# A change to a kernel

A Trainium2 kernel in Tile for eight cores. Each change is traced through the code before it is run; then its result is given, and at the end why.

## The inputs

From the reference program:

~~~python
kernel_name = 'mk_conv_seq_d1_conv_nchw256_8f67ee'
_drawn_inputs = setup_float32
def setup_float32(seed: int = 0):
    np.random.seed(seed)
    _w = jnp.asarray
    def _rec_inputs():
        import jax
        import jax.numpy as jnp
        _gk = jax.random.key(0)
        x = 7.22e-05 + 1 * jax.random.normal(jax.random.fold_in(_gk, 1), (32, 256, 32, 32), jnp.float32)
        return x
    x = _rec_inputs()
    def _L0_conv_setup():
        import jax, jax.numpy as jnp
        import numpy as np
        GROUPS = 8
        EPS = 1e-05
        def _group_norm(x, w, b):
            B, C, H, W = x.shape
            xr = x.reshape(B, GROUPS, C // GROUPS, H, W)
            mean = xr.mean(axis=(2, 3, 4), keepdims=True)
            var = xr.var(axis=(2, 3, 4), keepdims=True)
            h = (xr - mean) * jax.lax.rsqrt(var + EPS)
            h = h.reshape(B, C, H, W)
            return h * w[None, :, None, None] + b[None, :, None, None]
        key = jax.random.key(0)
        ks = jax.random.split(key, 4)
        B, C, H, W = (32, 256, 32, 32)
        x = jax.random.normal(ks[0], (B, C, H, W), dtype=jnp.float32)
        norm_w = jnp.ones((C,), dtype=jnp.float32)
        norm_b = jnp.zeros((C,), dtype=jnp.float32)
        qkv_w = jax.random.normal(ks[1], (3 * C, C), dtype=jnp.float32) * (1.0 / np.sqrt(C))
        qkv_b = jnp.zeros((3 * C,), dtype=jnp.float32)
        proj_w = jax.random.normal(ks[2], (C, C), dtype=jnp.float32) * (1.0 / np.sqrt(C))
        proj_b = jnp.zeros((C,), dtype=jnp.float32)
        return {'x': x, 'norm_w': norm_w, 'norm_b': norm_b, 'qkv_w': qkv_w, 'qkv_b': qkv_b, 'proj_w': proj_w, 'proj_b': proj_b}
    _L0_conv_all = _L0_conv_setup()
    _L0_conv_in = {k: v for k, v in _L0_conv_all.items() if k in ('norm_w', 'norm_b', 'qkv_w', 'qkv_b', 'proj_w', 'proj_b', )}
    del _L0_conv_all
    return {
        "x": x,
        "L0_conv_norm_w": _L0_conv_in["norm_w"],
        "L0_conv_norm_b": _L0_conv_in["norm_b"],
        "L0_conv_qkv_w": _L0_conv_in["qkv_w"],
        "L0_conv_qkv_b": _L0_conv_in["qkv_b"],
        "L0_conv_proj_w": _L0_conv_in["proj_w"],
        "L0_conv_proj_b": _L0_conv_in["proj_b"],
    }
def setup_float32(seed=0):
    import zlib
    import numpy as np
    out = dict(_drawn_inputs(seed))
    spreads = {'L0_conv_norm_w': (1.0, 0.2),
     'L0_conv_norm_b': (0.0, 0.1),
     'L0_conv_qkv_b': (0.0, 0.1),
     'L0_conv_proj_b': (0.0, 0.1)}
    factors = {}
    for name, (base, spread) in spreads.items():
        noise = np.random.default_rng([zlib.crc32(name.encode()), seed]).standard_normal(out[name].shape)
        drawn = base * np.exp(spread * noise) if base else spread * noise
        out[name] = jnp.asarray(drawn.astype(out[name].dtype))
    for name, factor in factors.items():
        out[name] = (out[name] * factor).astype(out[name].dtype)
    return out
def setup_inputs():
    return {k: jnp.asarray(v).astype(jnp.bfloat16) for k, v in setup_float32(0).items()}
~~~

## The kernel

This version passes the check below.

~~~python
import itertools
from concourse import mybir
from concourse import bass
from concourse.libnrt import PhysicalAddress, get_dma_mask_from_physical, logical_to_physical_core_id
from concourse.masks import make_identity
BF = mybir.dt.bfloat16
F32 = mybir.dt.float32
ALU = mybir.AluOpType
ACTF = mybir.ActivationFunctionType
ENG = mybir.EngineType
NB = 4
BLOCKS = [(b, q, 512) for b in range(NB - 1) for q in (0, 512)]
BLOCKS += [(NB - 1, q, 256) for q in range(0, 1024, 256)]
NCH = len(BLOCKS)
LN_SAFE = 40.0
def input_shard_spec():
    return {}
def target_of(arm):
    rank = arm.logical % 8
    pa = PhysicalAddress.from_phys(
        logical_to_physical_core_id(arm.logical - rank, arm.node_id_4), node_id=arm.node_id_4
    )
    return rank, pa
def kernel(tc, ins, outs):
    nc = tc.nc
    x = ins["x"].rearrange("b c h w -> b c (h w)")
    out = outs[0].rearrange("b c h w -> b c (h w)")
    with (
        tc.sbuf_pool(name="big", bufs=1) as big,
        tc.sbuf_pool(name="work", bufs=2) as work,
        tc.psum_pool(name="ps", bufs=2) as ps,
        tc.manual_schedule(engines={ENG.PE, ENG.Activation, ENG.DVE, ENG.Pool, ENG.SP}),
    ):
        land = [big.tile([128, 2, 7, nq], BF, name=f"land{n}") for n, (_, _, nq) in enumerate(BLOCKS)]
        xt = [big.tile([128, 2, 1024], BF, name=f"xt{b}") for b in range(NB)]
        wqkv = big.tile([128, 6, 256], BF, name="wqkv")
        wp = big.tile([128, 2, 256], BF, name="wp")
        vrow = big.tile([14, 128], BF, name="vrow")
        nc.scalar.preload_act_table_set("natural_log_exp_and_others")
        for arm in tc.SwitchCoreId([ENG.SP, ENG.Activation], n=128):
            src = x[arm.logical % 8 * NB].rearrange("(h p) n -> p h n", p=128)
            nc.sync.dma_start(out=xt[0][:, 0:1], in_=src[:, 0:1])
            nc.scalar.dma_start(out=xt[0][:, 1:2], in_=src[:, 1:2])
        nc.scalar.dma_start(out=wqkv[:], in_=ins["L0_conv_qkv_w"].rearrange("(t p) c -> p t c", p=128))
        nc.scalar.dma_start(out=wp[:], in_=ins["L0_conv_proj_w"].rearrange("(t p) c -> p t c", p=128))
        r0 = 0
        for nm, n in (("L0_conv_norm_w", 2), ("L0_conv_norm_b", 2), ("L0_conv_qkv_b", 6), ("L0_conv_proj_b", 2)):
            nc.sync.dma_start(out=vrow[r0:r0 + n, :], in_=ins[nm].rearrange("(t p) -> t p", p=128))
            r0 += n
        warm = big.tile([128, 512], BF, name="warm")
        nc.vector.memset(warm[:], 0.0)
        ident = big.tile([128, 128], BF, name="ident")
        make_identity(nc, ident[:])
        G = big.tile([128, 128], F32, name="G")
        nc.vector.memset(G[:], 0.0)
        for g in range(4):
            nc.vector.memset(G[32 * g:32 * g + 32, 32 * g:32 * g + 32], 1.0 / 32)
        ones = big.tile([128, 128], BF, name="ones")
        nc.gpsimd.memset(ones[:], 1.0)
        spare = work.tile([128, 8, 512], BF, name="P", tag="P")
        junk = spare[:, 0:2, :].rearrange("p a n -> p (a n)")
        mine = big.tile([128, NCH], F32, name="mine")
        flags = big.tile([128, 7, NCH], F32, name="flags")
        nc.gpsimd.memset(flags[:], 0.0)
        def mm_tile(dt=F32, n=512):
            return ps.tile([128, n], dt, name="mm", tag="mm", bufs=4)
        def sp_tile(dt=F32, n=2 * 512):
            return ps.tile([128, n], dt, name="sp", tag="sp", bufs=2)
        wps = sp_tile(F32, 512)
        def warm_up(k):
            for _ in range(k):
                nc.tensor.matmul(wps[:], lhsT=warm[:, 0:128], rhs=warm[:], start=True, stop=True)
        warm_up(9)
        M32 = big.tile([128, 2, 256], F32, name="M32")
        Mbf = big.tile([128, 2, 256], BF, name="Mbf")
        W32 = big.tile([128, 2, 256], F32, name="W32")
        Wbf = big.tile([128, 2, 256], BF, name="Wbf")
        wpT = big.tile([128, 2, 256], BF, name="wpT")
        vec = big.tile([128, 12], F32, name="vec")
        vecb = big.tile([128, 12], BF, name="vecb")
        cst = big.tile([128, 4], F32, name="cst")
        vt = [big.tile([128, 8, 256], BF, name=f"vt{i}") for i in range(2)]
        state = [dict() for _ in range(NB)]
        late = []
        def flush():
            todo = sorted(late, key=lambda t: t[0])
            late.clear()
            for _, f in todo:
                f()
        def stats_dve(b, h):
            s = state[b]
            if "mv" not in s:
                s["mv"] = work.tile([128, 2, 2], F32, name="mv", tag="mv")
            st = work.tile([128, 2, 6], F32, name="st", tag="st")
            ag = work.tile([128, 2], F32, name="ag", tag="ag")
            for i in range(2):
                nc.vector.bn_stats(st[:, i, :], xt[b][:, h, i * 512:(i + 1) * 512])
            nc.vector.bn_aggr(ag[:], st[:].rearrange("p a s -> p (a s)"))
            nc.vector.tensor_copy(s["mv"][:, 0, h:h + 1], ag[:, 0:1])
            nc.vector.scalar_tensor_tensor(s["mv"][:, 1, h:h + 1], ag[:, 0:1], ag[:, 0:1], ag[:, 1:2],
                                           op0=ALU.mult, op1=ALU.add)
        def stats_act(b, h):
            s = state[b]
            if "mv" not in s:
                s["mv"] = work.tile([128, 2, 2], F32, name="mv", tag="mv")
            nc.scalar.activation(junk, xt[b][:, h, :], ACTF.Identity, scale=1.0 / 1024,
                                 accum_out=s["mv"][:, 0, h:h + 1])
            nc.scalar.activation(junk, xt[b][:, h, :], ACTF.Square, scale=1.0 / 32,
                                 accum_out=s["mv"][:, 1, h:h + 1])
        def group(b):
            s = state[b]
            gps = mm_tile(F32, 4)
            nc.tensor.matmul(gps[:], lhsT=G[:], rhs=s["mv"][:].rearrange("p s h -> p (s h)"), start=True, stop=True)
            v2 = work.tile([128, 2], F32, name="v2", tag="v2")
            r = work.tile([128, 2], F32, name="r", tag="r")
            a = work.tile([128, 2], F32, name="a", tag="a")
            gm = work.tile([128, 2], F32, name="gm", tag="gm")
            mb = work.tile([128, 2], BF, name="mb", tag="mb")
            nc.vector.tensor_copy(gm[:], gps[:, 0:2])
            nc.vector.tensor_mul(v2[:], gm[:], gm[:])
            nc.vector.scalar_tensor_tensor(v2[:], gps[:, 2:4], 1e-5, v2[:], op0=ALU.add, op1=ALU.subtract)
            nc.scalar.activation(v2[:], v2[:], ACTF.Ln)
            nc.scalar.activation(r[:], v2[:], ACTF.Exp, scale=-0.5)
            nc.gpsimd.tensor_copy(mb[:], gm[:])
            nc.gpsimd.tensor_tensor(a[:], r[:], vec[:, 0:2], op=ALU.mult)
            s.update(r=r, a=a, mb=mb)
        def scale_one(b, key, src):
            s = state[b]
            s[key] = dst = work.tile([128, 2, 256], BF, name=key, tag=key)
            if key == "Mb" or b == 0:
                nc.vector.tensor_scalar_mul(dst[:, 0, :], src[:, 0, :], s["r"][:, 0:1])
                if b or key == "Wb":
                    nc.vector.tensor_scalar_mul(dst[:, 1, :], src[:, 1, :], s["r"][:, 1:2])
                else:
                    nc.scalar.activation(dst[:, 1, :], src[:, 1, :], ACTF.Identity, scale=s["r"][:, 1:2])
            else:
                for h in range(2):
                    nc.gpsimd.tensor_scalar_mul(dst[:, h, :], src[:, h, :], s["r"][:, h:h + 1])
        def offset(b, key, w, k):
            s = state[b]
            ups = mm_tile(F32, 2)
            for h in range(2):
                for c in range(2):
                    nc.tensor.matmul(ups[:, h:h + 1], lhsT=s[w][:, c, h * 128:(h + 1) * 128],
                                     rhs=s["mb"][:, c:c + 1], start=(c == 0), stop=(c == 1))
            s[key] = u = work.tile([128, 2], F32, name=key, tag=key, bufs=3)
            nc.vector.tensor_sub(u[:], cst[:, 2 * k:2 * k + 2], ups[:])
            if k == 0:
                nc.vector.tensor_mul(u[:], u[:], s["a"][:])
        def proj_t(b, q, h):
            s = state[b]
            if "t" not in s:
                s["t"] = work.tile([128, 2, 1024], BF, name="t", tag="t")
            p = mm_tile()
            for c in range(2):
                nc.tensor.matmul(p[:], lhsT=s["Mb"][:, c, h * 128:(h + 1) * 128],
                                 rhs=xt[b][:, c, q * 512:(q + 1) * 512], start=(c == 0), stop=(c == 1))
            return p
        def evac_t(b, q, h, p):
            s = state[b]
            dst = s["t"][:, h, q * 512:(q + 1) * 512]
            if h:
                nc.vector.tensor_scalar(dst, p[:], s["a"][:, h:h + 1], s["ut"][:, h:h + 1],
                                        op0=ALU.mult, op1=ALU.add)
            else:
                nc.scalar.activation(dst, p[:], ACTF.Identity, scale=s["a"][:, h:h + 1], bias=s["ut"][:, h:h + 1])
        def proj_v(b, j):
            s = state[b]
            p = mm_tile()
            for jj in range(2):
                for c in range(2):
                    nc.tensor.matmul(p[:, jj * 256:(jj + 1) * 256],
                                     lhsT=xt[b][:, c, (2 * j + jj) * 128:(2 * j + jj + 1) * 128],
                                     rhs=s["Wb"][:, c, :], start=(c == 0), stop=(c == 1))
            dst = vt[b % 2][:, 2 * j:2 * j + 2, :]
            copy = nc.vector.tensor_copy if j % 2 else nc.scalar.copy
            late.append((0, lambda: copy(dst, p[:].rearrange("p (j n) -> p j n", j=2))))
        blk = [dict() for _ in range(NCH)]
        def scores(n):
            b, q0, nq = BLOCKS[n]
            s = state[b]
            P = work.tile([128, 8, nq], BF, name="P", tag="P")
            A = work.tile([128, 2, nq], BF, name="A", tag="A")
            D = work.tile([128, nq], BF, name="D", tag="D")
            blk[n].update(P=P, D=D)
            def add(k):
                if k == 1:
                    nc.vector.tensor_add(A[:], P[:, 0:2, :], P[:, 2:4, :])
                else:
                    nc.vector.tensor_add(A[:], A[:], P[:, 2 * k:2 * k + 2, :])
                if k == 3:
                    nc.vector.tensor_add(D[:], A[:, 0, :], A[:, 1, :])
            g = 1024 // nq
            for k in range(8 // g):
                sp = sp_tile()
                for jj in range(g):
                    j = g * k + jj
                    for c in range(2):
                        nc.tensor.matmul(sp[:, jj * nq:(jj + 1) * nq], lhsT=xt[b][:, c, j * 128:(j + 1) * 128],
                                         rhs=s["t"][:, c, q0:q0 + nq], start=(c == 0), stop=(c == 1))
                flush()
                nc.scalar.activation(P[:, g * k:g * k + g, :], sp[:].rearrange("p (j n) -> p j n", j=g),
                                     ACTF.Exp, scale=1.0 / 16)
                for m in range(g * k // 2, g * (k + 1) // 2):
                    if m:
                        late.append((1, lambda m=m: add(m)))
                yield
        def attend(n, cc):
            b, q0, nq = BLOCKS[n]
            P, D = blk[n]["P"], blk[n]["D"]
            og = work.tile([128, 2, nq], BF, name="og", tag="og", bufs=3)
            rz = work.tile([128, 512], F32, name="rz", tag="rz")
            blk[n]["og"] = og
            def invert(zb):
                ln = work.tile([128, 512], F32, name="ln", tag="ln")
                nc.scalar.activation(ln[:, 0:nq], zb[:, 0:nq], ACTF.Ln)
                nc.scalar.activation(rz[:, 0:nq], ln[:, 0:nq], ACTF.Exp, scale=-1.0)
                late.append((3, lambda: nc.vector.tensor_reduce(
                    mine[:, n:n + 1], ln[:, 0:nq], axis=mybir.AxisListType.X, op=ALU.max, apply_absolute_value=True)))
            def finish(h, p):
                o = work.tile([128, 512], F32, name="o", tag="o")
                nc.vector.tensor_mul(o[:, 0:nq], p[:, 0:nq], rz[:, 0:nq])
                nc.vector.scalar_tensor_tensor(og[:, h, :], o[:, 0:nq], state[b]["uo"][:, h:h + 1],
                                               xt[b][:, h, q0:q0 + nq], op0=ALU.add, op1=ALU.add)
                ship(n, h, cc)
            for h in range(2):
                p = mm_tile()
                for jq in range(2):
                    for j in range(4 * jq, 4 * jq + 4):
                        nc.tensor.matmul(p[:, 0:nq], lhsT=vt[b % 2][:, j, h * 128:(h + 1) * 128], rhs=P[:, j, :],
                                         start=(j == 0), stop=(j == 7))
                    if h == 0 and jq == 1:
                        zb = mm_tile()
                        nc.tensor.matmul(zb[:, 0:nq], lhsT=ones[:], rhs=D[:], start=True, stop=True)
                        late.append((0, lambda zb=zb: invert(zb)))
                    if jq == 1:
                        late.append((2, lambda h=h, p=p: finish(h, p)))
                    yield
        def ship(n, h, cc):
            b, q0, nq = BLOCKS[n]
            og, sem = blk[n]["og"], cc.sems[2 * n + h]
            nc.sync.dma_start(out=out[b, h * 128:(h + 1) * 128, q0:q0 + nq], in_=og[:, h, :])
            for arm in tc.SwitchCoreId([ENG.Pool, ENG.SP], n=128):
                rank, pa = target_of(arm)
                if rank:
                    cc.remote_dma(
                        land[n][:, h, rank - 1], og[:, h, :], remote_sem=sem, pid=pa.pnc, routing_id=pa.rid,
                        dma_engine_mask=get_dma_mask_from_physical(arm.pa.phys, pa.phys),
                    )
                else:
                    if n + h == 0:
                        cc.wait_entry_barrier(synchronizes=[*(t[:] for t in land), flags[:]])
                    tot = 0
                    for r in range(1, 8):
                        src = logical_to_physical_core_id(arm.logical + r, arm.node_id_4)
                        tot += get_dma_mask_from_physical(src, arm.pa.phys).bit_count()
                    cc.wait_inc(sem, tot, acquire=[land[n][:, h]])
                    dst = out.rearrange("(r b) (h p) n -> b h p r n", b=NB, p=128)
                    nc.sync.dma_start(out=dst[b, h, :, 1:8, q0:q0 + nq], in_=land[n][:, h])
        def ship_flags(cc):
            for arm in tc.SwitchCoreId([ENG.Pool], n=128):
                rank, pa = target_of(arm)
                if rank:
                    cc.remote_dma(
                        flags[:, rank - 1], mine[:], remote_sem=cc.sems[2 * NCH], pid=pa.pnc, routing_id=pa.rid,
                        dma_engine_mask=get_dma_mask_from_physical(arm.pa.phys, pa.phys),
                    )
                else:
                    tot = 0
                    for r in range(1, 8):
                        src = logical_to_physical_core_id(arm.logical + r, arm.node_id_4)
                        tot += get_dma_mask_from_physical(src, arm.pa.phys).bit_count()
                    cc.wait_inc(cc.sems[2 * NCH], tot, acquire=[flags[:]])
        def run(*streams):
            todo = [[0, k, g] for k, g in streams]
            while todo:
                st = min(todo, key=lambda t: (t[0] + 0.5) / t[1])
                st[0] += 1
                if next(st[2], "end") == "end" or st[0] == st[1]:
                    for _ in st[2]:
                        pass
                    todo.remove(st)
        with tc.collective(replica_groups=[list(range(8))], shared_outs=[*(t[:] for t in land), flags[:]], sems=2 * NCH + 1) as cc:
            stats_act(0, 0)
            stats_dve(0, 1)
            for b in range(1, NB):
                nc.vector.memset(xt[b][:, 0:2, 0:1], 0.0)
            for arm in tc.SwitchCoreId([ENG.SP], n=128):
                for b in range(1, NB):
                    nc.sync.dma_start(out=xt[b][:], in_=x[arm.logical % 8 * NB + b].rearrange("(h p) n -> p h n", p=128))
            mps = sp_tile(F32, 512)
            for h in range(2):
                for o in range(2):
                    nc.tensor.matmul(mps[:, h * 256:(h + 1) * 256], lhsT=wqkv[:, o, h * 128:(h + 1) * 128],
                                     rhs=wqkv[:, 2 + o, :], start=(o == 0), stop=(o == 1))
            vps = mm_tile(BF, 16)
            nc.tensor.transpose(vps[:, 0:12], vrow[0:12, :], ident[0:12, 0:12])
            nc.vector.tensor_copy(vec[:], vps[:, 0:12])
            nc.gpsimd.tensor_copy(vecb[:], vec[:])
            for h in range(2):
                nc.scalar.activation(M32[:, h, :], mps[:, h * 256:(h + 1) * 256], ACTF.Identity, scale=vec[:, h:h + 1])
            group(0)
            tps = mm_tile(BF)
            for o in range(2):
                for t in range(2):
                    nc.tensor.transpose(tps[:, o * 256 + t * 128:o * 256 + (t + 1) * 128],
                                        wp[:, t, o * 128:(o + 1) * 128], ident[:])
            warm_up(3)
            nc.vector.tensor_copy(Mbf[:], mps[:, 0:512].rearrange("p (h n) -> p h n", h=2))
            scale_one(0, "Mb", M32)
            p00 = proj_t(0, 0, 0)
            p01 = proj_t(0, 0, 1)
            cps = ps.tile([128, 4], F32, name="sp", tag="sp", bufs=2)
            for h in range(2):
                hs = slice(h * 128, (h + 1) * 128)
                for o in range(2):
                    nc.tensor.matmul(cps[:, h:h + 1], lhsT=wqkv[:, 2 + o, hs], rhs=vecb[:, 4 + o:5 + o],
                                     start=(o == 0), stop=False)
                for c in range(2):
                    nc.tensor.matmul(cps[:, h:h + 1], lhsT=Mbf[:, c, hs], rhs=vecb[:, 2 + c:3 + c],
                                     start=False, stop=(c == 1))
            nc.vector.tensor_copy(cst[:, 0:2], cps[:, 0:2])
            offset(0, "ut", "Mb", 0)
            evac_t(0, 0, 0, p00)
            evac_t(0, 0, 1, p01)
            nc.vector.tensor_copy(wpT[:], tps[:].rearrange("p (h n) -> p h n", h=2))
            p10 = proj_t(0, 1, 0)
            p11 = proj_t(0, 1, 1)
            evac_t(0, 1, 0, p10)
            gw = mm_tile()
            for h in range(2):
                for o in range(2):
                    nc.tensor.matmul(gw[:, h * 256:(h + 1) * 256], lhsT=wqkv[:, 4 + o, h * 128:(h + 1) * 128],
                                     rhs=wpT[:, o, :], start=(o == 0), stop=(o == 1))
            for h in range(2):
                nc.vector.tensor_scalar_mul(W32[:, h, :], gw[:, h * 256:(h + 1) * 256], vec[:, h:h + 1])
            scale_one(0, "Wb", W32)
            evac_t(0, 1, 1, p11)
            nc.vector.tensor_copy(Wbf[:], gw[:].rearrange("p (h n) -> p h n", h=2))
            def const_v():
                cps = mm_tile(F32, 2)
                for h in range(2):
                    hs = slice(h * 128, (h + 1) * 128)
                    for o in range(2):
                        nc.tensor.matmul(cps[:, h:h + 1], lhsT=wpT[:, o, hs], rhs=vecb[:, 8 + o:9 + o],
                                         start=(o == 0), stop=False)
                    for c in range(2):
                        nc.tensor.matmul(cps[:, h:h + 1], lhsT=Wbf[:, c, hs], rhs=vecb[:, 2 + c:3 + c],
                                         start=False, stop=(c == 1))
                nc.vector.tensor_add(cst[:, 2:4], cps[:], vec[:, 10:12])
                offset(0, "uo", "Wb", 1)
                yield
            def stats(b):
                for h in range(2):
                    stats_dve(b, h)
                    yield
            def pause():
                yield
            def scales(b):
                group(b)
                yield
                scale_one(b, "Mb", M32)
                scale_one(b, "Wb", W32)
                yield
            def make_t(b):
                for q in range(2):
                    for h in range(2):
                        if q + h == 0:
                            p = proj_t(b, 0, 0)
                            offset(b, "ut", "Mb", 0)
                        else:
                            p = proj_t(b, q, h)
                        late.append((0, lambda q=q, h=h, p=p: evac_t(b, q, h, p)))
                        yield
            def make_v(b):
                for j in range(4):
                    proj_v(b, j)
                    if b and j == 1:
                        offset(b, "uo", "Wb", 1)
                    yield
            def s_len(n):
                return 8 * BLOCKS[n][2] // 1024
            for n in range(NCH):
                b, q0, nq = BLOCKS[n]
                streams = [(s_len(n), scores(n))]
                if n:
                    streams.append((4, attend(n - 1, cc)))
                if n == 0:
                    streams.append((5, itertools.chain(make_v(0), const_v())))
                    streams.append((3, itertools.chain(pause(), stats(1))))
                elif n == 1:
                    streams.append((6, itertools.chain(scales(1), make_t(1))))
                elif q0 == 0:
                    streams.append((4, make_v(b)))
                    if b + 1 < NB:
                        streams.append((4, itertools.chain(stats(b + 1), scales(b + 1))))
                elif q0 == 512 and b + 1 < NB:
                    streams.append((4, make_t(b + 1)))
                run(*streams)
            flush()
            for k in range(4):
                if k == 0:
                    tail = attend(NCH - 1, cc)
                next(tail)
                flush()
            ship_flags(cc)
            top = big.tile([128, 2], F32, name="top")
            safe = big.tile([128, 1], mybir.dt.int32, name="safe")
            nc.vector.tensor_reduce(top[:, 0:1], flags[:].rearrange("p r k -> p (r k)"), axis=mybir.AxisListType.X, op=ALU.max)
            nc.vector.tensor_reduce(top[:, 1:2], mine[:], axis=mybir.AxisListType.X, op=ALU.max)
            nc.vector.tensor_scalar(safe[:], top[:, 0:1], top[:, 1:2], LN_SAFE, op0=ALU.max, op1=ALU.is_le)
        def redo(b):
            xf = xt[0]
            nc.sync.dma_start(out=xf[:], in_=x[bass.ds(b, 1)].rearrange("o (h p) n -> p (o h) n", p=128))
            k = 0
            s = state[0] = dict()
            for h in range(2):
                stats_dve(k, h)
            group(k)
            scale_one(k, "Mb", M32)
            scale_one(k, "Wb", W32)
            offset(k, "ut", "Mb", 0)
            offset(k, "uo", "Wb", 1)
            for q in range(2):
                for h in range(2):
                    evac_t(k, q, h, proj_t(k, q, h))
            for j in range(4):
                proj_v(k, j)
                flush()
            with tc.For_i(0, 1024, 128) as q0:
                qs = bass.ds(q0, 128)
                sp = sp_tile()
                for g in range(2):
                    for c in range(2):
                        nc.tensor.matmul(sp[:, g * 512:(g + 1) * 512], lhsT=s["t"][:, c, qs],
                                         rhs=xf[:, c, g * 512:(g + 1) * 512], start=(c == 0), stop=(c == 1))
                m = work.tile([128, 1], F32, name="m", tag="m")
                z = work.tile([128, 1], F32, name="z", tag="z")
                nc.vector.tensor_reduce(m[:], sp[:], axis=mybir.AxisListType.X, op=ALU.max)
                nc.vector.tensor_scalar_mul(m[:], m[:], -1.0 / 16)
                both = work.tile([128, 8, 512], BF, name="P", tag="P")
                P = both[:, 0:2, :].rearrange("p a n -> p (a n)")
                PT = both[:, 2:4, :].rearrange("p a n -> p (a n)")
                nc.scalar.activation(P, sp[:], ACTF.Exp, scale=1.0 / 16, bias=m[:], accum_out=z[:])
                nc.vector.reciprocal(z[:], z[:])
                nc.vector.tensor_scalar_mul(P, P, z[:])
                pp = sp_tile(BF, 1024)
                for j in range(8):
                    nc.tensor.transpose(pp[:, j * 128:(j + 1) * 128], P[:, j * 128:(j + 1) * 128], ident[:])
                nc.scalar.copy(PT, pp[:])
                og = work.tile([128, 2, 128], BF, name="og", tag="og", bufs=3)
                for h in range(2):
                    av = mm_tile()
                    for j in range(8):
                        nc.tensor.matmul(av[:, 0:128], lhsT=vt[k % 2][:, j, h * 128:(h + 1) * 128],
                                         rhs=PT[:, j * 128:(j + 1) * 128], start=(j == 0), stop=(j == 7))
                    nc.vector.scalar_tensor_tensor(og[:, h, :], av[:, 0:128], s["uo"][:, h:h + 1], xf[:, h, qs],
                                                   op0=ALU.add, op1=ALU.add)
                nc.sync.dma_start(out=out[bass.ds(b, 1), :, qs].rearrange("o (h p) n -> p (o h) n", p=128), in_=og[:])
        ok = nc.values_load(safe[0:1, 0:1], min_val=0, max_val=1)
        with tc.If(ok == 0, preferred_fallthrough_block=False):
            with tc.For_i(0, NB * 8, 1) as b:
                redo(b)
~~~

## The check

Each version is built for the chip and then run in the instruction-level simulator with its race detector on. The run must end, and the outputs must be finite and agree with the reference within bounds. A version can fail by a data race, a semaphore race, a deadlock, NaN or inf, wrong values, a read of memory that it has not written, or a refusal by the build. The simulator fills memory that was never written with NaN and refuses most reads of bytes that still belong to an earlier tile. Tile gives a tile its slot at its first write; tiles of one tag take their slots in the order in which the code first writes them, while other ready work may be reordered; a deadlock over slots is found when the kernel is built.

## Change 1, to the kernel above

~~~diff
--- before.py
+++ after.py
@@ -12,6 +12,7 @@
 BLOCKS = [(b, q, 512) for b in range(NB - 1) for q in (0, 512)]
 BLOCKS += [(NB - 1, q, 256) for q in range(0, 1024, 256)]
 NCH = len(BLOCKS)
+CHUNKS = [c for n, (b, _, _) in enumerate(BLOCKS) for c in ([(n, (0, 1))] if b < NB - 1 else [(n, (0,)), (n, (1,))])]
 LN_SAFE = 40.0
 def input_shard_spec():
     return {}
@@ -40,7 +41,8 @@
         for arm in tc.SwitchCoreId([ENG.SP, ENG.Activation], n=128):
             src = x[arm.logical % 8 * NB].rearrange("(h p) n -> p h n", p=128)
             nc.sync.dma_start(out=xt[0][:, 0:1], in_=src[:, 0:1])
-            nc.scalar.dma_start(out=xt[0][:, 1:2], in_=src[:, 1:2])
+            for i in range(2):
+                nc.scalar.dma_start(out=xt[0][:, 1:2, i * 512:(i + 1) * 512], in_=src[:, 1:2, i * 512:(i + 1) * 512])
         nc.scalar.dma_start(out=wqkv[:], in_=ins["L0_conv_qkv_w"].rearrange("(t p) c -> p t c", p=128))
         nc.scalar.dma_start(out=wp[:], in_=ins["L0_conv_proj_w"].rearrange("(t p) c -> p t c", p=128))
         r0 = 0
@@ -124,18 +126,16 @@
             nc.gpsimd.tensor_copy(mb[:], gm[:])
             nc.gpsimd.tensor_tensor(a[:], r[:], vec[:, 0:2], op=ALU.mult)
             s.update(r=r, a=a, mb=mb)
-        def scale_one(b, key, src):
+        def scale_one(b, key, src, urgent=False):
             s = state[b]
             s[key] = dst = work.tile([128, 2, 256], BF, name=key, tag=key)
-            if key == "Mb" or b == 0:
-                nc.vector.tensor_scalar_mul(dst[:, 0, :], src[:, 0, :], s["r"][:, 0:1])
-                if b or key == "Wb":
-                    nc.vector.tensor_scalar_mul(dst[:, 1, :], src[:, 1, :], s["r"][:, 1:2])
+            for h in range(2):
+                if urgent:
+                    nc.vector.tensor_scalar(dst[:, h, :], src[:, h, :], s["r"][:, h:h + 1], vec[:, h:h + 1],
+                                            op0=ALU.mult, op1=ALU.mult)
                 else:
-                    nc.scalar.activation(dst[:, 1, :], src[:, 1, :], ACTF.Identity, scale=s["r"][:, 1:2])
-            else:
-                for h in range(2):
-                    nc.gpsimd.tensor_scalar_mul(dst[:, h, :], src[:, h, :], s["r"][:, h:h + 1])
+                    eng = nc.vector if key == "Mb" else nc.gpsimd
+                    eng.tensor_scalar_mul(dst[:, h, :], src[:, h, :], s["a"][:, h:h + 1])
         def offset(b, key, w, k):
             s = state[b]
             ups = mm_tile(F32, 2)
@@ -222,47 +222,53 @@
                 nc.vector.tensor_mul(o[:, 0:nq], p[:, 0:nq], rz[:, 0:nq])
                 nc.vector.scalar_tensor_tensor(og[:, h, :], o[:, 0:nq], state[b]["uo"][:, h:h + 1],
                                                xt[b][:, h, q0:q0 + nq], op0=ALU.add, op1=ALU.add)
-                ship(n, h, cc)
+                hs = next(hs for m, hs in CHUNKS if m == n and h in hs)
+                if h == hs[-1]:
+                    ship(n, hs, cc)
+            last = n == NCH - 1
             for h in range(2):
                 p = mm_tile()
                 for jq in range(2):
                     for j in range(4 * jq, 4 * jq + 4):
                         nc.tensor.matmul(p[:, 0:nq], lhsT=vt[b % 2][:, j, h * 128:(h + 1) * 128], rhs=P[:, j, :],
                                          start=(j == 0), stop=(j == 7))
-                    if h == 0 and jq == 1:
+                    if (h, jq) == ((1, 0) if last else (0, 1)):
                         zb = mm_tile()
                         nc.tensor.matmul(zb[:, 0:nq], lhsT=ones[:], rhs=D[:], start=True, stop=True)
                         late.append((0, lambda zb=zb: invert(zb)))
                     if jq == 1:
                         late.append((2, lambda h=h, p=p: finish(h, p)))
                     yield
-        def ship(n, h, cc):
+        def ship(n, hs, cc):
             b, q0, nq = BLOCKS[n]
-            og, sem = blk[n]["og"], cc.sems[2 * n + h]
-            nc.sync.dma_start(out=out[b, h * 128:(h + 1) * 128, q0:q0 + nq], in_=og[:, h, :])
+            og, sem = blk[n]["og"], cc.sems[CHUNKS.index((n, hs))]
+            h0, h1 = hs[0], hs[-1] + 1
+            nc.sync.dma_start(out=out[b, h0 * 128:h1 * 128, q0:q0 + nq].rearrange("(h p) n -> p h n", p=128),
+                              in_=og[:, h0:h1, :])
             for arm in tc.SwitchCoreId([ENG.Pool, ENG.SP], n=128):
                 rank, pa = target_of(arm)
                 if rank:
                     cc.remote_dma(
-                        land[n][:, h, rank - 1], og[:, h, :], remote_sem=sem, pid=pa.pnc, routing_id=pa.rid,
+                        land[n][:, h0:h1, rank - 1], og[:, h0:h1, :], remote_sem=sem, pid=pa.pnc, routing_id=pa.rid,
                         dma_engine_mask=get_dma_mask_from_physical(arm.pa.phys, pa.phys),
                     )
                 else:
-                    if n + h == 0:
+                    if n == 0:
                         cc.wait_entry_barrier(synchronizes=[*(t[:] for t in land), flags[:]])
                     tot = 0
                     for r in range(1, 8):
                         src = logical_to_physical_core_id(arm.logical + r, arm.node_id_4)
                         tot += get_dma_mask_from_physical(src, arm.pa.phys).bit_count()
-                    cc.wait_inc(sem, tot, acquire=[land[n][:, h]])
+                    cc.wait_inc(sem, tot, acquire=[land[n][:, h0:h1]])
                     dst = out.rearrange("(r b) (h p) n -> b h p r n", b=NB, p=128)
-                    nc.sync.dma_start(out=dst[b, h, :, 1:8, q0:q0 + nq], in_=land[n][:, h])
+                    for h in hs:
+                        nc.sync.dma_start(out=dst[b, h, :, 1:8, q0:q0 + nq], in_=land[n][:, h])
         def ship_flags(cc):
             for arm in tc.SwitchCoreId([ENG.Pool], n=128):
                 rank, pa = target_of(arm)
                 if rank:
                     cc.remote_dma(
-                        flags[:, rank - 1], mine[:], remote_sem=cc.sems[2 * NCH], pid=pa.pnc, routing_id=pa.rid,
+                        flags[:, rank - 1], mine[:], remote_sem=cc.sems[len(CHUNKS)], pid=pa.pnc, routing_id=pa.rid,
                         dma_engine_mask=get_dma_mask_from_physical(arm.pa.phys, pa.phys),
                     )
                 else:
@@ -270,7 +276,7 @@
                     for r in range(1, 8):
                         src = logical_to_physical_core_id(arm.logical + r, arm.node_id_4)
                         tot += get_dma_mask_from_physical(src, arm.pa.phys).bit_count()
-                    cc.wait_inc(cc.sems[2 * NCH], tot, acquire=[flags[:]])
+                    cc.wait_inc(cc.sems[len(CHUNKS)], tot, acquire=[flags[:]])
         def run(*streams):
             todo = [[0, k, g] for k, g in streams]
             while todo:
@@ -280,7 +286,7 @@
                     for _ in st[2]:
                         pass
                     todo.remove(st)
-        with tc.collective(replica_groups=[list(range(8))], shared_outs=[*(t[:] for t in land), flags[:]], sems=2 * NCH + 1) as cc:
+        with tc.collective(replica_groups=[list(range(8))], shared_outs=[*(t[:] for t in land), flags[:]], sems=len(CHUNKS) + 1) as cc:
             stats_act(0, 0)
             stats_dve(0, 1)
             for b in range(1, NB):
@@ -293,24 +299,19 @@
                 for o in range(2):
                     nc.tensor.matmul(mps[:, h * 256:(h + 1) * 256], lhsT=wqkv[:, o, h * 128:(h + 1) * 128],
                                      rhs=wqkv[:, 2 + o, :], start=(o == 0), stop=(o == 1))
+            nc.scalar.copy(M32[:], mps[:, 0:512].rearrange("p (h n) -> p h n", h=2))
             vps = mm_tile(BF, 16)
             nc.tensor.transpose(vps[:, 0:12], vrow[0:12, :], ident[0:12, 0:12])
             nc.vector.tensor_copy(vec[:], vps[:, 0:12])
             nc.gpsimd.tensor_copy(vecb[:], vec[:])
-            for h in range(2):
-                nc.scalar.activation(M32[:, h, :], mps[:, h * 256:(h + 1) * 256], ACTF.Identity, scale=vec[:, h:h + 1])
+            nc.gpsimd.tensor_copy(Mbf[:], M32[:])
             group(0)
             tps = mm_tile(BF)
             for o in range(2):
                 for t in range(2):
                     nc.tensor.transpose(tps[:, o * 256 + t * 128:o * 256 + (t + 1) * 128],
                                         wp[:, t, o * 128:(o + 1) * 128], ident[:])
-            warm_up(3)
-            nc.vector.tensor_copy(Mbf[:], mps[:, 0:512].rearrange("p (h n) -> p h n", h=2))
-            scale_one(0, "Mb", M32)
-            p00 = proj_t(0, 0, 0)
-            p01 = proj_t(0, 0, 1)
-            cps = ps.tile([128, 4], F32, name="sp", tag="sp", bufs=2)
+            cps = mm_tile(F32, 2)
             for h in range(2):
                 hs = slice(h * 128, (h + 1) * 128)
                 for o in range(2):
@@ -319,24 +320,27 @@
                 for c in range(2):
                     nc.tensor.matmul(cps[:, h:h + 1], lhsT=Mbf[:, c, hs], rhs=vecb[:, 2 + c:3 + c],
                                      start=False, stop=(c == 1))
-            nc.vector.tensor_copy(cst[:, 0:2], cps[:, 0:2])
+            warm_up(2)
+            nc.vector.tensor_copy(wpT[:], tps[:].rearrange("p (h n) -> p h n", h=2))
+            nc.vector.tensor_copy(cst[:, 0:2], cps[:])
+            scale_one(0, "Mb", M32, True)
             offset(0, "ut", "Mb", 0)
+            p00 = proj_t(0, 0, 0)
+            p01 = proj_t(0, 0, 1)
             evac_t(0, 0, 0, p00)
             evac_t(0, 0, 1, p01)
-            nc.vector.tensor_copy(wpT[:], tps[:].rearrange("p (h n) -> p h n", h=2))
-            p10 = proj_t(0, 1, 0)
-            p11 = proj_t(0, 1, 1)
-            evac_t(0, 1, 0, p10)
             gw = mm_tile()
             for h in range(2):
                 for o in range(2):
                     nc.tensor.matmul(gw[:, h * 256:(h + 1) * 256], lhsT=wqkv[:, 4 + o, h * 128:(h + 1) * 128],
                                      rhs=wpT[:, o, :], start=(o == 0), stop=(o == 1))
-            for h in range(2):
-                nc.vector.tensor_scalar_mul(W32[:, h, :], gw[:, h * 256:(h + 1) * 256], vec[:, h:h + 1])
-            scale_one(0, "Wb", W32)
+            p10 = proj_t(0, 1, 0)
+            p11 = proj_t(0, 1, 1)
+            nc.vector.tensor_copy(W32[:], gw[:].rearrange("p (h n) -> p h n", h=2))
+            evac_t(0, 1, 0, p10)
+            scale_one(0, "Wb", W32, True)
             evac_t(0, 1, 1, p11)
-            nc.vector.tensor_copy(Wbf[:], gw[:].rearrange("p (h n) -> p h n", h=2))
+            nc.gpsimd.tensor_copy(Wbf[:], W32[:])
             def const_v():
                 cps = mm_tile(F32, 2)
                 for h in range(2):
@@ -382,6 +386,8 @@
                 return 8 * BLOCKS[n][2] // 1024
             for n in range(NCH):
                 b, q0, nq = BLOCKS[n]
+                if n == 2:
+                    flush()
                 streams = [(s_len(n), scores(n))]
                 if n:
                     streams.append((4, attend(n - 1, cc)))
@@ -389,7 +395,7 @@
                     streams.append((5, itertools.chain(make_v(0), const_v())))
                     streams.append((3, itertools.chain(pause(), stats(1))))
                 elif n == 1:
-                    streams.append((6, itertools.chain(scales(1), make_t(1))))
+                    streams.append((7, itertools.chain(pause(), scales(1), make_t(1))))
                 elif q0 == 0:
                     streams.append((4, make_v(b)))
                     if b + 1 < NB:
~~~

### Trace

1. Hunks in order:
- `CHUNKS` added at module level.
- The load of `xt[0][:, 1:2]` becomes two 512-column DMAs on the scalar queue.
- `scale_one` gains `urgent`; otherwise it multiplies by `s["a"]`.
- `finish` ships per chunk. `attend` gets `last`, which moves `zb` and `invert` for the final block.
- `ship` takes `hs`, with semaphores indexed by chunk; `ship_flags` uses `cc.sems[len(CHUNKS)]`; the collective asks for `len(CHUNKS) + 1`.
- `M32` and `W32` lose the norm weight. `Mbf` and `Wbf` are cast on Pool from them. `cps` moves from tag sp to tag mm, `warm_up(3)` becomes 2, and the order of the setup changes.
- `flush()` at n == 2; a `pause()` and length 7 at n == 1.

2. `CHUNKS`: BLOCKS has 6 + 4 = 10 entries, of which 6 give one chunk and 4 give two, so 14. Semaphores 0..13 carry data and 14 the flags; 15 are requested. Each index is unique, and sender and waiter both use `CHUNKS.index((n, hs))`.

3. First load: columns 0:512 and 512:1024 of half 1 together cover what the single DMA did. `stats_dve(0, 1)` reads exactly those two ranges, and both DMAs write the tracked tile first.

4. Is the norm weight applied exactly once? Before, `M32` held M·w and Mb = M·w·r. Now `M32` is plain, the urgent form multiplies by `r` and `vec[:, h]`, and the other form by `a`, which `group` makes as r·w. Both equal the old product. `Mbf` and `Wbf` were plain copies of `mps` and `gw` and still are. `redo` uses the form with `a`, with `group(k)` run before. Values agree.

5. Operands. The urgent `tensor_scalar` has two pointer scalars, `r` and `vec`, both F32 as the one dtype register requires. Pool reads `M32`, `W32` and `a`, all SBUF, so the ban on Pool in PSUM is kept. The read of `mps` is on ScalarE, that of `gw` on VectorE. `vec` is written by `tensor_copy(vec[:], ...)` before `group(0)` uses it.

6. Slots of tag mm (4 of one bank) in setup: vps, gps, tps, cps fill them. Then ups needs one: vps was read by the `vec` copy. p00 can take that of gps, read inside `group`. p01 can take that of tps, whose `wpT` copy now stands before it. gw can take that of cps, read by the `cst` copy. p10 takes ups, p11 takes p00, evacuated by `evac_t(0, 0, 0, p00)`. Every release is written before the write that needs it. Tag sp now holds only wps and mps; `warm_up(2)` is the last use of wps and the M32 copy the last of mps, both before the first `sp_tile` in `scores`. No cycle.

7. Accumulation in `cps`: for h = 0 the start matmul, then three more, and only then h = 1's start. The second start clears the bank's bits, but the first group is already complete. It closes.

8. Streams at n == 1: pause (1) + scales (2) + make_t (4) = 7 yields, equal to the given length. Keys: scores .125, .375, .625, .875; third stream .071, .214, .357, .5, .643, .786, .929. The q = 0 evacuations are appended at .5 and .643 and flushed by .875. The last evacuation waits for the new `flush()` at n == 2, which runs before `scores(2)`. Live mm tiles peak at .5 with the h = 0 output, zb, the projection and ups: four, which fit, and ups is read at once.

9. `ship` for n = 0: `h == hs[-1]` is true only for h = 1, so it runs once and `if n == 0` reaches the entry barrier once. Source `og[:, 0:2, :]` is [128, 2, 512], `land[n][:, 0:2, rank - 1]` the same. Both halves of og are written before it, as finish(0) precedes finish(1). For n = 9 the chunks are (0,) and (1,), each with its own half. The increment total per chunk is one DMA's mask bits per sender, matching one `remote_dma` each.

10. `attend` for an ordinary block: at (h, jq) = (0, 1) it appends `(0, invert)` and `(2, finish(0))`. A flush sorts by key, so `rz` is written before `tensor_mul(o, p, rz)`. Correct for n = 0..8.

11. `attend` for n = 9, where `last` is true: is `invert` still before finish(0)? The tail loop is unchanged: `next(tail)` then `flush()`, four times.
- k = 0: (0, 0). The condition wants (1, 0); nothing is appended. Flush is empty of this block's work.
- k = 1: (0, 1). No zb. `late.append((2, ... finish(h, p)))` with h = 0. The flush runs finish(0) now.
- k = 2: (1, 0). zb is made, invert appended, the flush writes `rz`.
- k = 3: (1, 1). finish(1) and the `mine` reduction run.

So at k = 1 `nc.vector.tensor_mul(o[:, 0:nq], p[:, 0:nq], rz[:, 0:nq])` is traced before any write of this `rz`. The sort cannot help, as the two entries lie in different flushes. `rz` is a fresh `work.tile` of tag rz with 2 bufs; its only writer is the second activation in `invert`. Its slot is due only at that write, and the bytes there belong to an `rz` of an earlier block.

12. Does any line write `rz` sooner? The `flush()` before the loop precedes the creation of the generator. DVE is under `manual_schedule` and dependencies follow the traced order, so no read-after-write edge leads from invert to finish(0). This holds on every core and schedule.

13. `mine[:, 9]`: invert at k = 2 appends the reduction, and k = 3's flush runs it before `ship_flags`. That part closes.

14. Weighing: only step 11 remains open, and it is certain. The tile is read before its first write, so the expected report is a read of unwritten or foreign bytes. Less likely, the builder rejects the slotless read itself, or stale values pass through as wrong output. The forecast is a failure by such a read in the last block's first half.

Verdict before the run: it reads memory that it has not written, or goes out of bounds (chance of passing: 3 in 100).

### Result

The version was refused by the build.

~~~text
AssertionError: expected contiguous dims after the partition dim: ap=[[7168, 128], [3584, 2], [1, 512]]
~~~

## Trying a fix

The build refuses an access pattern with row 7168 = 2·7·512, then step 3584 = 7·512 with count 2, then a run of 512. That is `land[n][:, h0:h1, rank - 1]` for a 512-column block: between the two halves lie the other senders' slots. Before, `remote_dma` got one half; the merged send in `ship` set this off. `og[:, h0:h1, :]` is contiguous already. The repair places one sender's halves together and keeps each acquired range compact, so each chunk gets its own tile [128, 7, halves, nq]; merely swapping axes would interleave the split blocks' halves. Step 11's separate fault also stands: finish(0) of block 9 reads `rz` before `invert` writes it. Queueing finish(0) beside `invert` keeps the late `zb` and cures it.

~~~diff
--- before.py
+++ after.py
@@ -33,5 +33,5 @@
         tc.manual_schedule(engines={ENG.PE, ENG.Activation, ENG.DVE, ENG.Pool, ENG.SP}),
     ):
-        land = [big.tile([128, 2, 7, nq], BF, name=f"land{n}") for n, (_, _, nq) in enumerate(BLOCKS)]
+        land = [big.tile([128, 7, len(hs), BLOCKS[n][2]], BF, name=f"land{i}") for i, (n, hs) in enumerate(CHUNKS)]
         xt = [big.tile([128, 2, 1024], BF, name=f"xt{b}") for b in range(NB)]
         wqkv = big.tile([128, 6, 256], BF, name="wqkv")
@@ -227,6 +227,8 @@
                     ship(n, hs, cc)
             last = n == NCH - 1
+            halves = []
             for h in range(2):
                 p = mm_tile()
+                halves.append(p)
                 for jq in range(2):
                     for j in range(4 * jq, 4 * jq + 4):
@@ -237,10 +239,12 @@
                         nc.tensor.matmul(zb[:, 0:nq], lhsT=ones[:], rhs=D[:], start=True, stop=True)
                         late.append((0, lambda zb=zb: invert(zb)))
-                    if jq == 1:
-                        late.append((2, lambda h=h, p=p: finish(h, p)))
+                        late.append((2, lambda: finish(0, halves[0])))
+                    if (h, jq) == (1, 1):
+                        late.append((2, lambda: finish(1, halves[1])))
                     yield
         def ship(n, hs, cc):
             b, q0, nq = BLOCKS[n]
-            og, sem = blk[n]["og"], cc.sems[CHUNKS.index((n, hs))]
+            i = CHUNKS.index((n, hs))
+            og, sem, got = blk[n]["og"], cc.sems[i], land[i]
             h0, h1 = hs[0], hs[-1] + 1
             nc.sync.dma_start(out=out[b, h0 * 128:h1 * 128, q0:q0 + nq].rearrange("(h p) n -> p h n", p=128),
@@ -250,5 +254,5 @@
                 if rank:
                     cc.remote_dma(
-                        land[n][:, h0:h1, rank - 1], og[:, h0:h1, :], remote_sem=sem, pid=pa.pnc, routing_id=pa.rid,
+                        got[:, rank - 1], og[:, h0:h1, :], remote_sem=sem, pid=pa.pnc, routing_id=pa.rid,
                         dma_engine_mask=get_dma_mask_from_physical(arm.pa.phys, pa.phys),
                     )
@@ -260,8 +264,8 @@
                         src = logical_to_physical_core_id(arm.logical + r, arm.node_id_4)
                         tot += get_dma_mask_from_physical(src, arm.pa.phys).bit_count()
-                    cc.wait_inc(sem, tot, acquire=[land[n][:, h0:h1]])
+                    cc.wait_inc(sem, tot, acquire=[got[:]])
                     dst = out.rearrange("(r b) (h p) n -> b h p r n", b=NB, p=128)
                     for h in hs:
-                        nc.sync.dma_start(out=dst[b, h, :, 1:8, q0:q0 + nq], in_=land[n][:, h])
+                        nc.sync.dma_start(out=dst[b, h, :, 1:8, q0:q0 + nq], in_=got[:, :, h - h0])
         def ship_flags(cc):
             for arm in tc.SwitchCoreId([ENG.Pool], n=128):
~~~

A sender's destination now steps 512 over two halves of 512, so it is contiguous; single halves are too. Total landing bytes stay the same, with 14 tiles and flags shared instead of 11 buffers. In block 9 `invert` sorts before finish(0) in one flush, and two outputs plus `zb` fit the four mm slots. The store now reads seven strided runs per partition, which a local DMA should take. Remaining risk lies in the reordered setup and the larger shared list; a pass is likelier than not. Chance of passing: 80 in 100.

The patched version passed the check.

The run confirms both repairs together; neither was tested alone, and the patched version was not run on a chip. The patch cures both faults and keeps the merged send and the late `zb`. In block 9 finish(0), with its store and its send, is now queued one step later than before, at (1, 0) instead of (0, 1). The forecast's "The store now reads seven strided runs per partition" holds only for the two-half chunks; a single-half chunk's tile is read as one contiguous run.

## Why change 1 failed

One rule decides the refusal, and a second one bears on a fault that the build did not report. The first comes from the message: the builder wants the dims after the partition to merge into one contiguous run. The message names no call, but the only printed operand with these steps and counts is `land[n][:, h0:h1, rank - 1]`, and only `cc.remote_dma` takes it. The kernel before the change was protected by the integer `h` in its send, which left a single free dim.

The second comes from the check: a tile must be written before it is read. Before the change `invert` and finish(0) were queued at the same yield in every block, and the sort in `flush` put key 0 before key 2.

On a chip. The build refuses this version, so no program exists and nothing reaches a chip.

The trace in hindsight. Step 9 went wrong. It set the source `og[:, 0:2, :]` against the `land` slice and closed on "the same". Only shapes were compared; strides were never formed, although `h0:h1` spans a dim with the 7 ranks inside it.

Step 14's "only step 11 remains open" is therefore false. Its ranking also fails: `ship` for n = 0 is traced by the new `flush()` at n == 2, since the last step of `attend(0, cc)` appends `finish` for h = 1 after the last flush of the n = 1 trip. That is long before the tail loop reaches `finish(0)` of block 9.

Step 11's ordering fault is real in the traced code, but what it would have reported was not run. In the patched version `late.append((2, lambda: finish(0, halves[0])))` sits under the same condition as `invert`.

To carry over. When a change widens a `cc.remote_dma` operand from one index to a range, write out step and count of both operands, not only their shapes, and check that the dims after the partition merge into one contiguous run.
